# A change to a kernel

A Trainium2 kernel in raw Bass. Each change is traced through the code before it is run; then its result is given, and at the end why.

## The inputs

From the reference program:

~~~python
kernel_name = 'mk_macaron_d1_jaxref_r8_41a1f5'
~~~

The reference program's inputs, by name, type and shape:

~~~text
L0_attn_hidden_states: float32 [2, 512, 256]
L0_attn_Wq: float32 [256, 2048]
L0_attn_Wk: float32 [256, 2048]
L0_attn_Wv: float32 [256, 2048]
L0_attn_conv_q: float32 [4, 1, 2048]
L0_attn_conv_k: float32 [4, 1, 2048]
L0_attn_conv_v: float32 [4, 1, 2048]
L0_attn_Wb: float32 [256, 16]
L0_attn_Wfa: float32 [256, 128]
L0_attn_Wfb: float32 [128, 2048]
L0_attn_Wga: float32 [256, 128]
L0_attn_Wgb: float32 [128, 2048]
L0_attn_A_log: float32 [1, 1, 16, 1]
L0_attn_dt_bias: float32 [2048]
L0_attn_rms_scale: float32 [128]
L0_attn_Wo: float32 [2048, 256]
L0_ffn_W_base: float32 [256, 256]
L0_ffn_b_base: float32 [256]
L0_ffn_A_s: float32 [256, 16]
L0_ffn_B_s: float32 [16, 256]
L0_ffn_A_r: float32 [6, 256, 16]
L0_ffn_B_r: float32 [6, 16, 256]
L0_ffn_W_router: float32 [256, 6]
L0_ffn_b_router: float32 [6]
~~~

## The kernel

This version passes the check below. Parts that the changes do not touch are left out, as marked.

~~~python
from contextlib import ExitStack
import numpy as np
import concourse.bass as bass
from concourse import mybir
ALU = mybir.AluOpType
ACT = mybir.ActivationFunctionType
F32 = mybir.dt.float32
U8 = mybir.dt.uint8
AX = mybir.AxisListType
ds = bass.ds
P = 128
B, S, HID = 2, 512, 256
H, D = 16, 128
TAPS = 4
E, R, TOP = 6, 16, 2
T = B * S
C = 64
QUARTER = P // 4
NCH = S // C
KT = HID // P
G = 4
NG = H // G
UN = G * P
HU = UN // 2
LEVELS = [1 << l for l in range(C.bit_length() - 1)]
# ... lines 26 to 34 stand in the diff
ITEMS = G * B
HALF = NCH // 2
UC = G * C
HC = UC // 2
TT0, NMAT0, AQ0 = 0, 1, NL + 1
L_BANK = (7, 3, 0, 0, 6, 1)
Y_BANK = (None, 3, 4, 1, 5, 4)
TM_BANK = (None, 0, 3, 4, 5)
TT_BANK = (None, 7, 0, 6, 4, 2)
T0_BANK, DG_BANK, KT_BANK, VR_BANK, U_BANK, O_BANK, OT_BANK, WO_BANK = 0, 2, 6, 7, 3, 0, 4, 6
Q_BANK, K_BANK, NN_BANK, V_BANK, F_BANK, GT_BANK = 1, 5, 6, 7, 2, 4
FRONT_BANKS = (0, 3, 4)
TURN_BANKS = ((0, 2), (1, 3)), ((0, 2), FRONT_BANKS[0:2]), ((1, 2), (0, 4))
LOW_BANKS = (4, 5), (3, 5)
HW_BANKS = (6, 7), (7, 6)
S_BANK = 6
NCK = NG * NCH
PW = S // 2
def build(nc, a, out):
    ctx = ExitStack()
    with ctx:
        def sb(name, shape):
            return ctx.enter_context(nc.sbuf_tensor(name, shape, F32))
        def sems(names):
            return [ctx.enter_context(nc.semaphore(x)) for x in names.split()]
        psum = ctx.enter_context(nc.psum_tensor("psum", [P, 8, 512], F32))
        bank = [psum[:, i] for i in range(8)]
        ident = sb("ident", [P, P])
        id64 = sb("id64", [P, UC])
        ones = sb("ones", [P, P])
# ... lines 65 to 71 stand in the diff
        sq = sb("sq", [P, 2, UN])
        rr = sb("rr", [P, 2, UN])
# ... lines 74 to 81 stand in the diff
        w_a = sb("w_a", [P, KT, RW + E])
        w_b = sb("w_b", [NROW, HID])
        w_base = sb("w_base", [P, KT, HID])
        brow = sb("brow", [P, E])
        below = sb("below", [P, E * E])
        x = sb("x", [P, NCH, HID])
        gate = sb("gate", [P, 2, G * D])
        hT = sb("hT", [P, KT, T])
        st = sb("st", [P, 5, NCH])
        lg = sb("lg", [P, NCH, E])
        gt = sb("gt", [P, NCH, E])
        rk = sb("rk", [P, NCH, E])
        beats = sq[:, 0, 0:2 * HALF * E * E].rearrange("p (a c e f) -> p a c e f", a=2, c=HALF, e=E)
        sm = sb("sm", [P, 3, NCH])
        faT = sb("faT", [P, T])
        gaT = sb("gaT", [P, NCH, B, C])
        btok = sb("btok", [P, NCH, H])
        gw = sb("gw", [P, 3, KT, G * D])
        gfb = sb("gfb", [P, G * D])
        ggb = sb("ggb", [P, 2, G * D])
        gwo = sb("gwo", [P, 2, G, HID])
        qkv = sb("qkv", [P, 3, G, B, S])
        scratch = qkv[:, 2].rearrange("p g b s -> p (g b s)")
        hn = scratch[:, 0:NCH * HID].rearrange("p (c d) -> p c d", c=NCH)
        hw = scratch[:, NCH * HID:NCH * (HID + NROW)].rearrange("p (c r) -> p c r", c=NCH)
        hwT = scratch[0:NROW, NCH * (HID + NROW):NCH * (HID + NROW + P)].rearrange("p (c r) -> p c r", c=NCH)
# ... lines 108 to 113 left out
        wbeta = flat_q[:, low_at + 2 * KT * D:low_at + 2 * KT * D + KT * H].rearrange("p (k r) -> p k r", k=KT)
# ... lines 115 to 118 left out
        beta16 = gate[0:H, :, :].rearrange("p a n -> p (a n)")
        kq = sb("kq", [P, 2, 2, UN])
        ks = sb("ks", [P, 2, UN])
        bb = sb("bb", [P, 2, UN])
        beta_rows = nc.dram_tensor("beta_rows", (NG * NCH, UN), F32, kind="Internal").ap()
        kraw = sb("kraw", [P, 2, UN])
        tots = [None] + [sb(f"tot{h}", [P, UN // h])[:, :] for h in LEVELS[1:]]
        gamma = sb("gamma", [P, 2, UN // C])
        pairs = sb("pairs", [P, NL + 3, UC])
        tt = pairs[:, TT0:TT0 + 2]
        nmat = pairs[:, NMAT0:NMAT0 + NL]
        aq = pairs[:, AQ0:AQ0 + 2]
        fmat = sb("fmat", [P, NL - 1, UC])
        state = sb("state", [P, B, UN])
        ssq = sb("ssq", [P, 3, G])
        mhalf = sb("mhalf", [P, G])
        eps_sum = sb("eps_sum", [P, G])
        in_x = sems("in_x_first in_x_second")
        in_small, in_ffn, in_low, stored = sems("in_small in_ffn in_low stored")
        ident_ready, pool_chain, dve_chain, act_chain = sems("ident_ready pool_chain dve_chain act_chain")
        rows_done, chan_ready = sems("rows_done chan_ready")
        ln_centred, ln_rstd, ln_ready, ln_tr, hT_act, hT_dve = sems("ln_centred ln_rstd ln_ready ln_tr hT_act hT_dve")
        f_low, f_sub, f_exp, f_hw, f_hwT, f_hwTs, f_out, x_ready = sems("f_low f_sub f_exp f_hw f_hwT f_hwTs f_out x_ready")
        low_done, low_copied, beta_done, beta_exp, beta_ready, beta_turned, beta_copied = sems("low_done low_copied beta_done beta_exp beta_ready beta_turned beta_copied")
        pool_free, early_squared = sems("pool_free early_squared")
        wos_ready, rms_chain = sems("wos_ready rms_chain")
        in_beta = sems("in_beta_even in_beta_odd")
# ... lines 146 to 152 stand in the diff
            "decayed2 decayed3 decayed5 diag_done diag_ready f_done")
        gate_done, history_in, history_out, k_done, k_norm_ready, k_normed = sems(
            "gate_done history_in history_out k_done k_norm_ready k_normed")
        k_squared, kb_ready, kept0, kept1, kept2, kept4 = sems(
            "k_squared kb_ready kept0 kept1 kept2 kept4")
        kept5, kq_ready, kraw_ready, kst_done, kst_ready, level0_done = sems(
            "kept5 kq_ready kraw_ready kst_done kst_ready level0_done")
        level1_done, level2_done, level3_done, level4_done, level5_done, natural1_done = sems(
            "level1_done level2_done level3_done level4_done level5_done natural1_done")
        natural1_ready, natural2_done, natural2_ready, natural3_done, natural3_ready, natural4_done = sems(
            "natural1_ready natural2_done natural2_ready natural3_done natural3_ready natural4_done")
        natural4_ready, norm_done, norm_ln, o_done, og_ready, on_ready = sems(
            "natural4_ready norm_done norm_ln o_done og_ready on_ready")
        os_done, osq_ready, ot_done, ot_ready, q_done, q_norm_ready = sems(
            "os_done osq_ready ot_done ot_ready q_done q_norm_ready")
        q_normed, qraw_ready, r_done, rms_ready, s_done, sdec_ready = sems(
            "q_normed qraw_ready r_done rms_ready s_done sdec_ready")
        sp_ready, state_ready, summed2, summed3, summed4, summed5 = sems(
            "sp_ready state_ready summed2 summed3 summed4 summed5")
        t0_done, t0_ready, totals1_ready, totals2_ready, turned1_done, turned1_ready = sems(
            "t0_done t0_ready totals1_ready totals2_ready turned1_done turned1_ready")
        turned2_done, turned2_ready, turned3_done, turned3_ready, turned4_done, turned4_ready = sems(
            "turned2_done turned2_ready turned3_done turned3_ready turned4_done turned4_ready")
        turned5_done, turned5_ready, turned_cleared, u_done, us_ready, v_conv2_done = sems(
            "turned5_done turned5_ready turned_cleared u_done us_ready v_conv2_done")
        v_conv3_done, v_copied, v_done, v_tapped, vs_ready, wo_done = sems(
# ... lines 179 to 186 stand in the diff
        def normed(f, k):
            if f == 2 and k == 0:
                return early_hn
            return hn[:, tiles_of(k)]
        def by_batch(ap):
            return [ap[b].rearrange("(c i) d -> i c d", i=C) for b in range(B)]
        def chunk(buf, c):
            return buf[:, :, :, ds(c * C, C)]
        def gbi(ap):
            return ap.rearrange("p (g b i) -> p g b i", g=G, b=B)
        def gbi2(ap):
            return ap.rearrange("p a (m i) -> p a m i", i=C)
        def half_low(ap, h):
            return ap[:, :, h * PW:(h + 1) * PW]
        def two(ap):
            return ap.rearrange("p (b s) -> p b s", b=B)
        def head_of(i):
            return i // (2 * G) * G + i % G
        def half_of(ap, i):
            h = i // G % 2
            return ap[:, :, h * PW:(h + 1) * PW]
        def piece(t, i):
            return half_of(qkv[:, t, i % G], i)
        def tap_weight(t, tap, i):
            return chan[:, t * TAPS + tap, head_of(i):head_of(i) + 1]
# ... lines 212 to 246 left out
        def _(eng):
# ... lines 248 to 262 left out
            TH = TAPS * H
            for dst, src in (
# ... lines 265 to 267 left out
                    (rows2[TH:TH + H, :], a["dt_bias"].rearrange("(h d) -> h d", d=D)),
                    (rows2[TH + H:TH + H + 1, :], a["rms_scale"].rearrange("(a d) -> a d", a=1)),
                    (negA[:, :], a["A_log"].rearrange("a b h c -> (a b c) h").broadcast_to((P, H)))):
# ... lines 271 to 290 left out
            for g in range(NG):
                eng.dma_start(beta_rows[g * NCH:(g + 1) * NCH, :].rearrange("c (u m) -> u c m", u=G),
                              beta16[g * G:(g + 1) * G, :].rearrange("u (c m) -> u c m", c=NCH)).then_inc(beta_stored, 16)
            eng.wait_ge(beta_stored, 16 * NG)
            for n in range(NCK):
# ... lines 296 to 298 left out
                eng.dma_start(bb[:, n % 2], beta_rows[n:n + 1, :].broadcast_to((P, UN))).then_inc(in_beta[n % 2], 16)
                if c < G and g + 1 < NG:
                    eng.wait_ge(f_done, n + G + 1)
                    head_weights(g + 1, c)
                if c == G and 1 <= g < NG - 1:
                    eng.wait_ge(gate_done, NCH * g)
                    gate_weights(g + 1)
                    eng.wait_ge(wo_done, NCH * g)
                    output_weights(g + 1)
            for i in range(2):
                eng.wait_ge(x_ready, 3 + i)
                for b in range(B):
                    eng.dma_start(by_batch(out)[b][:, tiles_of(i), :],
                                  x[b * C:(b + 1) * C, tiles_of(i), :]).then_inc(stored, 16)
            eng.wait_ge(stored, 32 * B)
        def move_hT(f, kt, i):
            src = bank[TURN_BANKS[f][i][kt]]
            if f == 1:
                return (hT[:, kt].rearrange("p (b c i) -> p c b i", b=B, c=NCH)[:, tiles_of(i)],
                        src[:, :].rearrange("p (c b i) -> p c b i", b=B, c=HALF))
            return hT[:, kt, i * 512:(i + 1) * 512], src[:, :]
        def base_of(j, c):
            return bank[TURN_BANKS[2 * j][c // HALF][c % HALF // 2]][:, (c % 2) * HID:(c % 2 + 1) * HID]
        @block.gpsimd
        def _(eng):
            eng.memset(ones[:, :], 1.0)
# ... lines 325 to 331 stand in the diff
            eng.wait_ge(pool_chain, 1)
            eng.affine_select(out=ident[:, :], in_=ident[:, :], compare_op=ALU.not_equal, fill=1.0,
                              base=0, pattern=[[-1, P]], channel_multiplier=1).then_inc(ident_ready, 1)
            eng.memset(fmasks, 1.0)
            eng.memset(pairs[:, :, :], 0.0).then_inc(pool_chain, 1)
            eng.wait_ge(pool_chain, 2)
            for b in range(B):
                eng.tensor_copy(
                    id64[rows(b), :].rearrange("p (u i) -> p u i", u=G),
                    ident[rows(b), rows(b)].rearrange("p (o i) -> p o i", o=1).broadcast_to((C, G, C))).then_inc(pool_chain, 1)
                eng.wait_ge(pool_chain, 3 + b)
            def level_mask(l, base, step, mult):
                h = LEVELS[l]
                v = fmasks[:, l, :].rearrange("p (n t) -> p n t", t=h)
                return eng.affine_select(out=v, in_=v, compare_op=ALU.is_ge, fill=0.0, base=base,
                                         pattern=[[step, P // (2 * h)], [0, h]], channel_multiplier=mult)
            for l, h in enumerate(LEVELS):
                last = level_mask(l, 0, -2 * h, 1)
            last.then_inc(pool_chain, 1)
            eng.wait_ge(pool_chain, 5)
            for l, h in enumerate(LEVELS):
                level_mask(l, h - 1, 2 * h, -1)
            for l in range(1, NL):
                last = eng.tensor_copy(fmat[:, l - 1], id64[:, :])
            last.then_inc(pool_chain, 1)
# ... lines 357 to 372 left out
            def after(sem, count):
                if count > 0:
                    eng.wait_ge(sem, min(count, NCK))
            def block_totals(p, l, first=None):
                if l:
                    lower, upper = totals(l)
                    return eng.tensor_tensor(tots[l + 1], lower, upper, ALU.mult)
                lower, upper = first_pairs(first)
                return eng.tensor_tensor(tots[1].rearrange("p (m n) -> p m n", m=G * B), lower, upper, ALU.mult)
# ... lines 382 to 389 left out
            def slot(t):
                p, q = t % 2, 1 - t % 2
                im4 = t + 4
                nm1 = t + 1
# ... lines 394 to 401 left out
                    if n2 >= 27:
                        after(turned4_ready, n2 + 1)
                    clear_turned(p).then_inc(turned_cleared, 1)
                if 0 <= n0 < NCK:
                    after(turned_cleared, n0 - 1)
                    after(decayed2, n0)
                    after(totals1_ready, n0 + 1)
                    block_totals(p, 1).then_inc(totals2_ready, 1)
                if 0 <= n2 < NCK:
                    after(turned_cleared, n2 + 1)
                    after(osq_ready, n2 + 1)
                    eng.tensor_tensor(ssq[:, 1], ssq[:, 0], eps_sum[:, :], ALU.add).then_inc(rms_chain, 1)
                    eng.wait_ge(rms_chain, n2 + 1)
                    eng.tensor_tensor(ssq[:, 2], ssq[:, 1], mhalf[:, :], ALU.pow).then_inc(rms_ready, 1)
                if 0 <= im4 < NCK:
                    after(turned_cleared, im4 - 5)
                    if im4 <= 5:
                        after(v_conv3_done, im4)
                    history_in_of(im4).then_inc(history_in, 1)
                    after(turned_cleared, im4 - 5)
                    after(history_in, im4 + 1)
                    if im4 <= 5:
                        after(k_normed, im4 + 1)
                    if im4 <= 5:
                        after(v_copied, im4 + 1)
# ... lines 427 to 434 stand in the diff
                eng.wait_ge(turned_cleared, NCK - 2)
                eng.wait_ge(early_squared, 1)
                eng.tensor_tensor(st[:, 3, tiles_of(0)], st[:, 2, tiles_of(0)], eps_ln[:, :], ALU.add).then_inc(pool_chain, 1)
                eng.wait_ge(pool_chain, 10)
                eng.tensor_tensor(st[:, 4, tiles_of(0)], st[:, 3, tiles_of(0)], mhalf[:, 0:HALF], ALU.pow).then_inc(ln_rstd, 1)
            for t in range(-5, NCK):
                slot(t)
            early_inverse()
            eng.wait_ge(ln_rstd, 5)
            for t in range(NCK, NCK + 2):
                slot(t)
        @block.scalar
        def _(eng):
            chain = [0]
            def link(ins):
                chain[0] += 1
                ins.then_inc(act_chain, 1)
                eng.wait_ge(act_chain, chain[0])
            def ln_scales(f, k):
                i = tiles_of(k)
                eng.wait_ge(ln_centred, 2 * f + k + 1)
                for c in range(k * HALF, (k + 1) * HALF):
                    last = eng.activation(junk[:, c], hn[:, c], ACT.Square, accum_out=st[:, 2, c:c + 1])
                link(last)
                link(eng.activation(st[:, 3, i], st[:, 2, i], ACT.Ln, bias=eps[:, 1:2], scale=1.0 / HID))
                eng.activation(st[:, 4, i], st[:, 3, i], ACT.Exp, scale=-0.5).then_inc(ln_rstd, 1)
# ... lines 461 to 463 left out
            def ffn_exponent(j, i):
                eng.wait_ge(f_sub, 2 * j + i + 1)
                eng.activation(gt[:, tiles_of(i), :], lg[:, tiles_of(i), :], ACT.Exp).then_inc(f_exp, 1)
# ... lines 467 to 470 left out
            eng.preload_act_table_set(LN_EXP)
# ... lines 472 to 477 left out
            link(eng.activation(negA[:, :], negA[:, :], ACT.Exp))
            link(eng.activation(negA[:, :], negA[:, :], ACT.Copy, scale=-1.0))
# ... lines 480 to 493 left out
            def beta_exponent():
                eng.wait_ge(beta_done, 1)
                eng.activation(btok[:, :, :].rearrange("p c h -> p (c h)"), bank[FRONT_BANKS[2]][:, 0:NCH * H], ACT.Exp,
                               scale=-1.0).then_inc(beta_exp, 1)
            def beta_copies():
                for i in range(2):
                    eng.wait_ge(beta_turned, i + 1)
                    eng.activation(beta16[:, i * HALF * P:(i + 1) * HALF * P], bank[FRONT_BANKS[i]][0:H, :], ACT.Copy,
                                   scale=-1.0).then_inc(beta_copied, 1)
            def after(sem, count):
                if count > 0:
                    eng.wait_ge(sem, min(count, NCK))
            loaded = [LN_EXP]
            def table(name):
                if loaded[0] != name:
                    eng.preload_act_table_set(name)
                    loaded[0] = name
# ... lines 511 to 516 left out
            def inverse_norm(t):
                for h in range(2):
                    last = eng.activation(rr[rows(h), t], rl[rows(t)], ACT.Exp, scale=-0.5)
                return last
            def decay_state(p, n):
                for b in range(B):
                    for u in range(G if (n + 1) % NCH else 1):
                        last = eng.activation(unit(sdec[:, b], u), unit(state[:, b], u), ACT.Copy,
                                              scale=gamma[:, p, u * B + b:u * B + b + 1])
                return last
            def square_output():
                for u in range(G):
                    last = eng.activation(unit(osq, u), unit(bank[O_BANK], u), ACT.Square, accum_out=ssq[:, 0, u:u + 1])
                return last
            def scale_output():
                for u in range(G):
                    last = eng.activation(unit(og, u), unit(og, u), ACT.Copy, scale=ssq[:, 2, u:u + 1])
                return last
            def slot(t):
# ... lines 536 to 538 left out
                nm1 = t + 1
# ... lines 540 to 544 left out
                if 0 <= im4 < NCK:
                    after(vs_ready, im4 - 4)
                    eng.activation(piece(2, im4), two(bank[V_BANK]), ACT.Copy, scale=tap_weight(2, TAPS - 1, im4)).then_inc(v_tapped, 1)
# ... lines 548 to 551 left out
                    if n2 >= 31:
                        after(o_done, n2 + 1)
                    square_output().then_inc(osq_ready, 1)
                    if n2 == NCK - 1:
                        ln_move(2, 0)
                    decay_state(p, n2).then_inc(sdec_ready, 1)
                if 0 <= n1 < NCK:
                    after(turned3_done, n1 + 1)
                    copy_turned(q, 3).then_inc(turned3_ready, 1)
                if 0 <= n2 < NCK:
                    after(og_ready, n2 + 1)
                    after(rms_ready, n2 + 1)
                    scale_output().then_inc(on_ready, 1)
                if 0 <= n1 < NCK:
                    after(natural4_done, n1 + 1)
                    copy_natural(4).then_inc(natural4_ready, 1)
                if 0 <= im4 < NCK:
                    if im4 == 0:
                        ln_move(1, 1)
                        decay_low(0)
                    if im4 == 1:
                        gate_low(0)
                        decay_low(1)
                    if im4 == 2:
                        gate_low(1)
                        beta_exponent()
# ... lines 578 to 599 stand in the diff
                if 0 <= im5 < NCK:
                    if im5 <= 4:
                        after(q_done, im5 + 1)
                    eng.activation(sq[:, 0], bank[Q_BANK][:, :], ACT.Square)
                    if im5 <= 6:
                        after(k_done, im5 + 1)
                    eng.activation(sq[:, 1], bank[K_BANK][:, :], ACT.Square).then_inc(k_squared, 1)
                if 0 <= n1 < NCK:
                    after(kst_done, n1 + 1)
                    eng.activation(kst, bank[KT_BANK][:, :], ACT.Copy).then_inc(kst_ready, 1)
                    after(turned4_done, n1 + 1)
                    copy_turned(q, 4).then_inc(turned4_ready, 1)
                if 0 <= im4 < NCK:
                    table(LN_EXP)
                    after(sp_ready, im4 + 1)
                    eng.activation(half_of(dec[:, im4 % G], im4), two(sp), ACT.Exp, scale=negA[:, head_of(im4):head_of(im4) + 1]).then_inc(dec_ready, 1)
                if 0 <= n1 < NCK:
                    after(r_done, n1 + 1)
                    eng.activation(rs, bank[VR_BANK][:, :], ACT.Copy)
                if 0 <= n0 < NCK:
                    after(natural1_done, n0 + 1)
                    copy_natural(1).then_inc(natural1_ready, 1)
                if 0 <= im5 < NCK:
                    table(LN_EXP)
                    if im5 <= 4:
                        after(norm_done, im5 + 1)
                    eng.activation(rl, bank[NN_BANK][:, :], ACT.Ln, bias=eps[:, 0:1]).then_inc(norm_ln, 1)
# ... lines 627 to 629 left out
                if 0 <= im5 < NCK:
                    table(LN_EXP)
# ... lines 632 to 636 left out
                if 0 <= n1 < NCK:
                    after(u_done, n1 + 1)
                    eng.activation(us, bank[U_BANK][:, :], ACT.Copy).then_inc(us_ready, 1)
                if 0 <= im5 < NCK:
                    table(LN_EXP)
                    inverse_norm(1).then_inc(k_norm_ready, 1)
                if 0 <= nm1 < NCK:
                    table(SILU_TANH)
                    after(conv3_done, nm1 + 4)
                    eng.activation(gbi(kraw[:, 0]), chunk(qkv[:, 1], nm1 % NCH), ACT.Silu).then_inc(kraw_ready, 1)
                if 0 <= n0 < NCK:
                    table(SILU_TANH)
                    after(gate_done, n0 + 1)
                    eng.wait_ge(beta_stored, 16 * NG)
                    eng.activation(gate[:, n0 % 2], bank[GT_BANK][:, :], ACT.Tanh, scale=0.5)
# ... lines 652 to 660 left out
                if 0 <= nm1 < NCK:
                    table(SILU_TANH)
                    eng.activation(gbi(kraw[:, 1]), chunk(qkv[:, 0], nm1 % NCH), ACT.Silu).then_inc(qraw_ready, 1)
                if 0 <= n0 < NCK:
                    table(SILU_TANH)
                    eng.activation(gbi(vs), chunk(qkv[:, 2], n0 % NCH), ACT.Silu).then_inc(vs_ready, 1)
# ... lines 667 to 670 left out
            for c in range(HALF):
                last = eng.activation(early_junk[:, c], early_hn[:, c], ACT.Square, scale=float(HID) ** -0.5,
# ... lines 673 to 676 left out
            table(LN_EXP)
# ... lines 678 to 685 left out
        def _(eng):
# ... lines 687 to 726 left out
            nrow2 = TAPS * H + H + 1
# ... lines 728 to 749 left out
            def beta_columns():
                for b in range(B):
                    for c in range(NCH):
                        for kt in range(KT):
                            last = eng.matmul(bank[FRONT_BANKS[2]][b * C:(b + 1) * C, c * H:(c + 1) * H],
# ... lines 755 to 757 left out
            def beta_turn():
                eng.wait_ge(beta_ready, 1)
                for c in range(NCH):
                    last = eng.transpose(bank[FRONT_BANKS[c // HALF]][0:H, (c % HALF) * P:(c % HALF + 1) * P], btok[:, c, :], ident[:, :])
                    if c % HALF == HALF - 1:
                        last.then_inc(beta_turned, 1)
            def after(sem, count):
                if count > 0:
                    eng.wait_ge(sem, min(count, NCK))
# ... lines 767 to 772 left out
            def decay_columns(i):
                hh, h = i % G, i // G % 2
                return eng.matmul(two(bank[F_BANK]), gfb[:, hh * D:(hh + 1) * D],
# ... lines 776 to 861 left out
            def solve(p):
                for u in range(G):
                    for b in range(B):
                        last = eng.matmul(unit(bank[U_BANK], u)[rows(b), :], cell(tt[:, p], b, u), unit(rs, u)[rows(b), :],
                                          start=True, stop=True)
                return last
            def queries_new(p):
                for u in range(G):
                    for b in range(B):
                        last = eng.matmul(unit(bank[O_BANK], u)[rows(b), :], cell(aq[:, p], b, u), unit(us, u)[rows(b), :],
                                          start=False, stop=True, skip_group_check=True)
                return last
            def new_state(n):
                for u, b in cells((n + 1) % NCH):
                    last = eng.matmul(unit(bank[S_BANK + b], u), unit(kst, u)[rows(b), :], unit(us, u)[rows(b), :],
# ... lines 877 to 882 left out
            def turn_values():
                for u in range(G):
                    last = eng.matmul(unit(bank[VR_BANK], u), unit(vs, u), ident[:, :], start=(u == 0), stop=False,
                                      is_transpose=True, skip_group_check=True)
                return last
            def turn_output():
                for u in range(G):
                    last = eng.transpose(unit(bank[OT_BANK], u), unit(og, u), ident[:, :])
                return last
            def project_output(n):
                for u in range(G):
                    last = eng.matmul(bank[WO_BANK][:, 0:HID], unit(oT, u), gwo[:, n // NCH % 2, u, :],
                                      start=(u == 0), stop=(u == G - 1))
                return last
            def slot(t):
# ... lines 898 to 939 left out
                    after(v_tapped, n0 + 5)
                    level_products(p, 0).then_inc(level0_done, 1)
                if 0 <= n1 < NCK:
                    if n1 >= 31:
                        after(kept4, n1 + 1)
                    inverse_turned(q, 3).then_inc(turned3_done, 1)
                    after(natural3_ready, n1 + 1)
                    inverse_y(4).then_inc(y4_done, 1)
                if 0 <= im4 < NCK:
                    if im4 == 0:
                        ln_turn(1, 1)
                        eng.wait_ge(in_low, 16 * N_LOW)
                        low_rank(wfa, 0, 2)
                        eng.wait_ge(low_copied, 1)
                    if im4 == 1:
                        ln_turned(1, 1)
                        low_rank(wga, 0, 0)
                        low_rank(wfa, 1, 2)
                    if im4 == 2:
                        low_rank(wga, 1, 1)
                        eng.wait_ge(low_copied, 3)
                        beta_columns()
                    if im4 == 3:
                        eng.wait_ge(low_copied, 4)
                        beta_turn()
# ... lines 965 to 972 stand in the diff
                    after(kept5, im5 - 5)
                    if im5 <= 4:
                        after(q_normed, im5)
                    columns(im5, 0, Q_BANK).then_inc(q_done, 1)
                if 0 <= n0 < NCK:
                    after(kept0, n0 + 1)
                    first_natural(p).then_inc(t0_done, 1)
                if 0 <= n1 < NCK:
                    after(summed4, n1 + 1)
                    after(turned3_ready, n1 + 1)
                    inverse_natural(q, 4).then_inc(natural4_done, 1)
                if 0 <= n2 < NCK:
                    if n2 >= 31:
                        after(x_added, n2)
                    new_state(n2).then_inc(s_done, 1)
                if 0 <= n1 < NCK:
                    after(natural4_ready, n1 + 1)
                    inverse_y(5).then_inc(y5_done, 1)
                if 0 <= n0 < NCK:
                    level_products(p, 1).then_inc(level1_done, 1)
                if 0 <= im5 < NCK:
                    if im5 <= 4:
                        after(k_normed, im5)
                    columns(im5, 1, K_BANK).then_inc(k_done, 1)
                if 0 <= n2 < NCK:
# ... lines 998 to 1016 left out
                if 0 <= n0 < NCK:
                    after(decayed1, n0 + 1)
# ... lines 1019 to 1069 left out
        def _(eng):
# ... lines 1071 to 1075 left out
            def ln_centre(f, k):
                i = tiles_of(k)
                link(eng.tensor_reduce(st[:, 0, i], x[:, i, :], AX.X, ALU.add))
                link(eng.tensor_scalar(st[:, 1, i], st[:, 0, i], 1.0 / HID, None, ALU.mult))
                eng.tensor_tensor(normed(f, k), x[:, i, :], spread(st[:, 1, i], HID), ALU.subtract).then_inc(ln_centred, 1)
            def ln_scale(f, k):
                i = tiles_of(k)
                eng.wait_ge(ln_rstd, 2 * f + k + 1)
                eng.tensor_tensor(normed(f, k), normed(f, k), spread(st[:, 4, i], HID), ALU.mult).then_inc(ln_ready, 1)
# ... lines 1085 to 1089 left out
            def ffn_logits(j, i):
                s = tiles_of(i)
                eng.wait_ge(f_low, 2 * j + i + 1)
                link(eng.tensor_tensor(lg[:, s, :], low_of(j, i)[:, :, RW:RW + E],
                                       brow[:, :].rearrange("p (o e) -> p o e", o=1).broadcast_to((P, HALF, E)), ALU.add))
                link(eng.tensor_reduce(sm[:, 0, s], lg[:, s, :], AX.X, ALU.max))
                eng.tensor_tensor(lg[:, s, :], lg[:, s, :], spread(sm[:, 0, s], E), ALU.subtract).then_inc(f_sub, 1)
            def ffn_gates(j, i):
                s = tiles_of(i)
                eng.wait_ge(f_exp, 2 * j + i + 1)
                link(eng.tensor_reduce(sm[:, 1, s], gt[:, s, :], AX.X, ALU.add))
                link(eng.reciprocal(sm[:, 2, s], sm[:, 1, s]))
                link(eng.tensor_tensor(gt[:, s, :], gt[:, s, :], spread(sm[:, 2, s], E), ALU.mult))
# ... lines 1103 to 1107 left out
                link(eng.tensor_tensor(beats[:, 1], beats[:, 1], lower, ALU.mult))
                link(eng.tensor_tensor(beats[:, 0], beats[:, 0], beats[:, 1], ALU.max))
                link(eng.tensor_reduce(rk[:, s, :], beats[:, 0], AX.X, ALU.add))
                link(eng.scalar_tensor_tensor(out=gt[:, s, :], in0=rk[:, s, :], scalar=float(TOP), in1=gt[:, s, :],
                                              op0=ALU.is_lt, op1=ALU.mult))
                eng.memset(hw[:, s, RW:NROW], 1.0)
                eng.tensor_copy(hw[:, s, 0:R], low_of(j, i)[:, :, 0:R])
                eng.tensor_tensor(
                    hw[:, s, R:RW].rearrange("p c (e r) -> p c e r", e=E),
                    low_of(j, i)[:, :, R:RW].rearrange("p c (e r) -> p c e r", e=E),
                    gt[:, s, :].rearrange("p c (e o) -> p c e o", o=1).broadcast_to((P, HALF, E, R)), ALU.mult).then_inc(f_hw, 1)
            def ffn_add(j, k):
                for i in range(2 * k, 2 * k + 2):
                    eng.wait_ge(f_out, NCH // 2 * j + i + 1)
                    v = x[:, 2 * i:2 * i + 2, :].rearrange("p c d -> p (c d)")
                    last = eng.scalar_tensor_tensor(out=v, in0=bank[TURN_BANKS[2 * j][k][i % 2]][:, :], scalar=0.5, in1=v,
                                                    op0=ALU.mult, op1=ALU.add)
                last.then_inc(x_ready, 1)
                eng.wait_ge(x_ready, 2 * j + k + 1)
            def output_scale(g):
                eng.wait_ge(in_wo[g % 2], 16 * (g // 2) + 16)
                eng.tensor_scalar(gwo[:, g % 2], gwo[:, g % 2], rmsc[:, :], -0.5 * float(D) ** 0.5, ALU.mult, ALU.mult).then_inc(wos_ready, 1)
            eng.memset(psum[:, :, 0:UC], 0.0)
            for k in range(2):
                eng.wait_ge(in_x[k], 16 * B)
                ln_centre(0, k)
            for k in range(2):
                ln_scale(0, k)
            for k in range(2):
                ln_move(0, k)
            flat = chan[:, :, :].rearrange("p r h -> p (r h)")
            nrow2 = TAPS * H + H
            eng.wait_ge(rows_done, 1)
            eng.tensor_copy(flat[:, 0:P], bank[6][:, 0:P])
# ... lines 1142 to 1148 stand in the diff
            ffn_gates(0, 0)
            ffn_logits(0, 1)
            ffn_gates(0, 1)
            for k in range(2):
                ffn_add(0, k)
                ln_centre(1, k)
            ln_scale(1, 0)
            ln_move(1, 0)
            ln_scale(1, 1)
            def beta_inverse():
                eng.wait_ge(beta_exp, 1)
                link(eng.tensor_scalar(btok[:, :, :], btok[:, :, :], 1.0, None, ALU.add))
                eng.reciprocal(btok[:, :, :], btok[:, :, :]).then_inc(beta_ready, 1)
            def after(sem, count):
                if count > 0:
                    eng.wait_ge(sem, min(count, NCK))
            def conv(tap, i):
                for t in range(2):
                    src = pad[:, t, :, tap:tap + PW]
                    if tap == 0:
                        last = eng.tensor_scalar(piece(t, i), src, tap_weight(t, 0, i), None, ALU.mult)
                    else:
                        last = eng.scalar_tensor_tensor(out=piece(t, i), in0=src, scalar=tap_weight(t, tap, i),
                                                        in1=piece(t, i), op0=ALU.mult, op1=ALU.add)
                return last
            def conv_v(tap, i):
                return eng.scalar_tensor_tensor(out=piece(2, i), in0=pad[:, 2, :, tap:tap + PW], scalar=tap_weight(2, tap, i),
                                                in1=piece(2, i), op0=ALU.mult, op1=ALU.add)
            def inverse_sum(l):
                h = LEVELS[l]
                lower = [half(v, h, 0) for v in (fmat[:, l - 1], id64[:, :])]
                return eng.tensor_tensor(lower[0], lower[1], blocks(bank[Y_BANK[l]][:, 0:HC], h), ALU.add)
            def update_state(n):
                if n % NCH == NCH - 1:
                    return eng.memset(state[:, :, :], 0.0)
                return eng.tensor_tensor(state[:, :, :], sdec[:, :, :], psum[:, S_BANK:S_BANK + 2], ALU.add)
            def add_output(n):
                return eng.tensor_tensor(x[:, n % NCH, :], x[:, n % NCH, :], bank[WO_BANK][:, 0:HID], ALU.add)
            def decays(p, l, first=None):
                h = LEVELS[l]
                if l:
                    lower, upper = totals(l)
                    nb = HU // h
                    eng.tensor_tensor(half(kq[:, p], h, 1), half(kq[:, p], h, 1),
                                      lower.rearrange("p (a n o) -> p a n o", a=1, o=1).broadcast_to((P, 2, nb, h)), ALU.mult)
                    last = eng.tensor_tensor(half(ks[:, p], h, 0), half(ks[:, p], h, 0), spread(upper, h), ALU.mult)
                    if l == 1:
                        return last
                    return eng.tensor_tensor(tots[l + 1] if l < NL - 1 else gamma[:, p], lower, upper, ALU.mult)
                gb = G * B
                lower, upper = first_pairs(first)
                kq_u = kq[:, p].rearrange("p a (m n t) -> p a m n t", m=gb, t=2)[:, :, :, :, 1]
                ks_l = ks[:, p].rearrange("p (m n t) -> p m n t", m=gb, t=2)[:, :, :, 0]
                eng.tensor_tensor(kq_u, kq_u, lower.rearrange("p (a m) n -> p a m n", a=1).broadcast_to((P, 2, gb, C // 2)),
                                  ALU.mult)
                return eng.tensor_tensor(ks_l, ks_l, upper, ALU.mult)
            def keep_pairs(p, l):
                h = LEVELS[l]
                o = pair(NMAT0 + l if l else TT0 + p, AQ0 + p)
                mask = masks[:, l].rearrange("p (a n t) -> p a n t", a=2, t=h)
                return eng.copy_predicated(half(o, h, 1), mask,
                                           bank[L_BANK[l]][:, 0:UC].rearrange("p (a n t) -> p a n t", a=2, t=h))
            def slot(t):
                p, q = t % 2, 1 - t % 2
                im5 = t + 5
                im4 = t + 4
                nm1 = t + 1
                n0 = t
                n1 = t - 1
                n2 = t - 2
                if 0 <= im4 < NCK:
                    after(conv0_done, im4 + 1)
                    conv(1, im4).then_inc(conv1_done, 1)
                    if im4 == 0:
# ... lines 1223 to 1230 stand in the diff
                    after(level2_done, n0 + 1)
                    keep_pairs(p, 2).then_inc(kept2, 1)
                    decays(p, 2).then_inc(decayed2, 1)
                if 0 <= im4 < NCK:
                    after(conv1_done, im4 + 1)
                    conv(2, im4).then_inc(conv2_done, 1)
                    conv_v(1, im4).then_inc(v_conv2_done, 1)
                if 0 <= n0 < NCK:
                    after(level3_done, n0 + 1)
                    keep_pairs(p, 3)
                    after(y2_done, n0 + 1)
                    inverse_sum(2).then_inc(summed2, 1)
                    decays(p, 3).then_inc(decayed3, 1)
                if 0 <= im4 < NCK:
                    after(conv2_done, im4 + 1)
                    conv(3, im4).then_inc(conv3_done, 1)
                if 0 <= n2 < NCK:
                    if n2 < NCK - 1:
                        after(wo_done, n2 + 1)
                        add_output(n2).then_inc(x_added, 1)
                if 0 <= im5 < NCK:
                    after(conv3_done, im5)
                    after(q_norm_ready, im5 + 1)
                    if im5 <= 6:
                        after(history_out, im5)
                    eng.tensor_tensor(pad[:, 0, :, TAPS - 1:], two(bank[Q_BANK]), two(rr[:, 0]), ALU.mult).then_inc(q_normed, 1)
# ... lines 1257 to 1260 left out
                if 0 <= im5 < NCK:
                    after(k_norm_ready, im5 + 1)
                    eng.tensor_tensor(pad[:, 1, :, TAPS - 1:], two(bank[K_BANK]), two(rr[:, 1]), ALU.mult).then_inc(k_normed, 1)
                if 0 <= nm1 < NCK:
                    after(kraw_ready, nm1 + 1)
                    eng.wait_ge(in_beta[q], 16 * (nm1 // 2) + 16)
                    eng.tensor_tensor(ks[:, q], kraw[:, 0], bb[:, q], ALU.mult).then_inc(kb_ready, 1)
# ... lines 1268 to 1273 left out
                if 0 <= nm1 < NCK:
                    after(os_done, nm1 - 1)
                    after(qraw_ready, nm1 + 1)
                    eng.tensor_tensor(gbi2(kq[:, q]), gbi2(kraw[:, :, :]), spread_pair(chunk(dec, nm1 % NCH)), ALU.mult).then_inc(kq_ready, 1)
                    after(diag_done, nm1 + 1)
                    eng.tensor_tensor(aq[:, q], id64[:, :], bank[DG_BANK][:, 0:UC], ALU.mult).then_inc(diag_ready, 1)
# ... lines 1280 to 1283 left out
                if 0 <= nm1 < NCK:
                    after(level0_done, nm1 + 1)
                    decays(q, 0, chunk(dec, nm1 % NCH))
                if 0 <= n1 < NCK:
                    after(osq_ready, n1 + 1)
                    eng.scalar_tensor_tensor(out=og, in0=gate[:, n1 % 2], scalar=1.0, in1=bank[O_BANK][:, :], op0=ALU.add, op1=ALU.mult).then_inc(og_ready, 1)
                if 0 <= nm1 < NCK:
                    after(diag_ready, nm1 + 1)
# ... lines 1292 to 1313 left out
                if 0 <= nm1 < NCK:
                    after(level1_done, nm1 + 1)
                    keep_pairs(q, 1).then_inc(kept1, 1)
                    decays(q, 1).then_inc(decayed1, 1)
# ... lines 1318 to 1346 left out
def kernel(**inputs):
# ... lines 1348 to 1353 left out
    for name in _INS:
        v = _np.ascontiguousarray(inputs[name])
        arrays[f"in_{name}"] = v
        short = _PRE.get(name) or name.split("_", 2)[2]
# ... lines 1358 to 1362 left out
~~~

## The check

Each version is built for the chip and then run in the instruction-level simulator with its race detector on. The run must end, and the outputs must be finite and agree with the reference within bounds. A version can fail by a data race, a semaphore race, a deadlock, NaN or inf, wrong values, a read of memory that it has not written, or a refusal by the build. The simulator fills memory that was never written with NaN and refuses most reads of bytes that still belong to an earlier tile.

## Change 1, to the kernel above

~~~diff
--- before.py
+++ after.py
@@ -26,9 +26,9 @@
 NL = len(LEVELS)
 LN_EXP = "natural_log_exp_and_others"
 SILU_TANH = "silu_and_others"
+SOFTPLUS = "softplus"
 EPS_L2, EPS_RMS, EPS_LN = 1e-6, 1e-5, 1e-5
 SCALE = float(D) ** -0.5
-SOFT_MAX = 40.0
 RW = (1 + E) * R
 NROW = RW + 1
 DT = 3 * TAPS
@@ -65,7 +65,7 @@
         masks = ctx.enter_context(nc.sbuf_tensor("masks", [P, NL, HU], U8))
         eps = sb("eps", [P, 2])
         eps_ln = sb("eps_ln", [P, HALF])
-        rs, us, osq, og, oT, kst, vs, zc, sp = (sb(x, [P, UN])[:, :] for x in "rs us osq og oT kst vs zc sp".split())
+        rs, us, osq, og, oT, kst, vs, sp = (sb(x, [P, UN])[:, :] for x in "rs us osq og oT kst vs sp".split())
         sdec = sb("sdec", [P, B, UN])
         tmat = sb("tmat", [P, UC])[:, :]
         rows1, rows2 = rs[:, 0:P], rs[:, P:2 * P]
@@ -74,8 +74,6 @@
         rl = sb("rl", [P, UN])[:, :]
         pad = sb("pad", [P, 3, B, TAPS - 1 + PW])
         hist = sb("hist", [P, G, 3, B, TAPS - 1])
-        clip = sb("clip", [P, H])
-        soft_max = sb("soft_max", [P, 1])
         chan = sb("chan", [P, DT + 1, H])
         rmsc = sb("rmsc", [P, 1])
         negA = sb("negA", [P, H])
@@ -146,7 +144,7 @@
         in_gate = sems("in_gate_even in_gate_odd")
         in_wo = sems("in_wo_even in_wo_odd")
         in_w = sems("in_w0 in_w1 in_w2 in_w3")
-        beta_stored, clip_ready = sems("beta_stored clip_ready")
+        beta_stored, = sems("beta_stored")
         conv0_done, conv1_done, conv2_done, conv3_done, dec_ready, decayed1 = sems(
             "conv0_done conv1_done conv2_done conv3_done dec_ready decayed1")
         decayed2, decayed3, decayed5, diag_done, diag_ready, f_done = sems(
@@ -179,8 +177,6 @@
             "v_conv3_done v_copied v_done v_tapped vs_ready wo_done")
         x_added, y1_done, y2_done, y3_done, y4_done, y5_done = sems(
             "x_added y1_done y2_done y3_done y4_done y5_done")
-        z_clipped, z_exp, z_ln = sems(
-            "z_clipped z_exp z_ln")
         block = ctx.enter_context(nc.Block())
         def tiles_of(i):
             return slice(i * HALF, (i + 1) * HALF)
@@ -325,7 +321,6 @@
             for i, v in enumerate((EPS_L2, EPS_LN)):
                 eng.memset(eps[:, i:i + 1], v)
             eng.memset(mhalf[:, :], -0.5)
-            eng.memset(soft_max[:, :], SOFT_MAX)
             eng.memset(eps_ln[:, :], EPS_LN)
             eng.memset(eps_sum[:, :], EPS_RMS * D / (SCALE * SCALE))
             eng.memset(ident[:, :], 0.0).then_inc(pool_chain, 1)
@@ -427,8 +422,7 @@
                     eng.tensor_copy(hist[:, im4 % G], pad[:, :, :, PW:]).then_inc(history_out, 1)
                 if 0 <= nm1 < NCK:
                     after(turned_cleared, nm1 - 2)
-                    if nm1 >= 29:
-                        after(decayed1, nm1)
+                    after(decayed1, nm1)
                     after(dec_ready, nm1 + 4)
                     block_totals(q, 0, chunk(dec, nm1 % NCH)).then_inc(totals1_ready, 1)
             def early_inverse():
@@ -578,22 +572,16 @@
                     if im4 == 3:
                         beta_copies()
                     if im4 == 0:
-                        eng.wait_ge(clip_ready, 1)
-                    if im4 <= 4:
-                        after(f_done, im4 + 1)
-                    eng.activation(zc, bank[F_BANK][:, :], ACT.Relu, bias=clip[:, head_of(im4):head_of(im4) + 1], scale=-1.0).then_inc(z_clipped, 1)
-                    table(LN_EXP)
-                    after(z_clipped, im4 + 1)
-                    eng.activation(zc, zc, ACT.Exp, bias=soft_max[:, :], scale=-1.0).then_inc(z_exp, 1)
+                        eng.wait_ge(chan_ready, 1)
+                    table(SOFTPLUS)
+                    after(f_done, im4 + 1)
+                    eng.activation(sp, bank[F_BANK][:, :], ACT.Softplus,
+                                   bias=chan[:, DT, head_of(im4):head_of(im4) + 1]).then_inc(sp_ready, 1)
                 if 0 <= n0 < NCK:
                     if n0 <= 0:
                         after(t0_done, n0 + 1)
                     after(y5_done, n0)
                     eng.activation(tmat, bank[T0_BANK][:, 0:UC], ACT.Copy).then_inc(t0_ready, 1)
-                if 0 <= im4 < NCK:
-                    table(LN_EXP)
-                    after(z_exp, im4 + 1)
-                    eng.activation(sp, zc, ACT.Ln, bias=1.0).then_inc(z_ln, 1)
                 if 0 <= n2 < NCK:
                     after(ot_done, n2 + 1)
                     eng.activation(oT, bank[OT_BANK][:, :], ACT.Copy).then_inc(ot_ready, 1)
@@ -965,8 +953,7 @@
                     if im4 == 4:
                         eng.wait_ge(low_copied, 3)
                     after(diag_ready, im4 - 3)
-                    if im4 <= 3:
-                        after(sp_ready, im4)
+                    after(sp_ready, im4)
                     decay_columns(im4).then_inc(f_done, 1)
                 if 0 <= im5 < NCK:
                     eng.wait_ge(in_w[im5 % G], 64 * (im5 // (2 * G)) + 64)
@@ -1142,7 +1129,6 @@
             eng.tensor_copy(flat[:, P:P + nrow2], bank[7][:, 0:nrow2])
             eng.tensor_copy(rmsc[:, :], bank[7][:, nrow2:nrow2 + 1]).then_inc(chan_ready, 1)
             eng.wait_ge(chan_ready, 1)
-            eng.tensor_scalar(clip[:, :], chan[:, DT, :], -1.0, SOFT_MAX, ALU.mult, ALU.add).then_inc(clip_ready, 1)
             eng.wait_ge(in_ffn, 16 * N_FFN)
             eng.wait_ge(pool_free, 1)
             ffn_logits(0, 0)
@@ -1223,8 +1209,6 @@
                         ln_move(1, 1)
                     if im4 == 2:
                         beta_inverse()
-                    after(z_ln, im4 + 1)
-                    eng.scalar_tensor_tensor(out=sp, in0=bank[F_BANK][:, :], scalar=chan[:, DT, head_of(im4):head_of(im4) + 1], in1=sp, op0=ALU.add, op1=ALU.max).then_inc(sp_ready, 1)
                 if 0 <= n0 < NCK:
                     after(y1_done, n0 + 1)
                     inverse_sum(1)
~~~

### Trace

1. The diff in order.
- Adds the set name `SOFTPLUS = "softplus"`, drops `SOFT_MAX`.
- Drops buffers `zc`, `clip`, `soft_max`.
- Drops semaphores `clip_ready`, `z_clipped`, `z_exp`, `z_ln`; `beta_stored, = sems("beta_stored")` unpacks a list of one.
- Pool: drops one memset; `after(decayed1, nm1)` becomes unconditional.
- ACT: Relu, Exp, Ln on `zc` become one `ACT.Softplus` from F_BANK (2) to `sp`, incrementing `sp_ready`; waits are `chan_ready` at im4 = 0 and `f_done` always.
- PE: `after(sp_ready, im4)` becomes unconditional before `decay_columns`.
- DVE: drops the `clip` op, the wait `after(z_ln, im4 + 1)`, and the op that read bank 2 and wrote `sp`.

2. Values. The old chain: relu(40 - b - F), then exp(40 - that) = exp(min(F + b, 40)), then ln(1 + .), then max with F + b. That is softplus(F + b). The new instruction computes func(scale * in + bias) with bias `chan[:, DT, head]`, a [P, 1] operand. Same function, same operand layout. `chan` is written by DVE before `chan_ready`, which ACT awaits at im4 = 0.

3. Table sets. Does `table(SOFTPLUS)` leave Exp with the wrong set? At im4 = 2 `beta_exponent()` uses Exp before `table(SOFTPLUS)`; slot t = -3 ended in LN_EXP, since nm1 = -2 runs no Silu. Later, `table(LN_EXP)` precedes the `dec` Exp. The Square and Copy between are cheap functions; the Trainium skill's ScalarE page says cheap functions are in every set. Whether a set has the exact name "softplus" the Trainium skill does not say; this stays a build risk.

4. `sp` reuse. Writer is Softplus on ACT; reader is the `dec` Exp on ACT, behind `after(sp_ready, im4 + 1)`. The next Softplus follows ACT's own wait `after(norm_ln, im5 + 1)`, whose increment ACT issues behind that Exp. No other engine touches `sp` now.

5. Bank 2. PE's `decay_columns(im4)` waits `after(sp_ready, im4)`, so the previous Softplus read is over, and `after(diag_ready, im4 - 3)`, so DVE's previous DG read is over. Can PE's diagonal product for nm1 land while Softplus reads F? Its inputs include `kraw[:, 1]`, which ACT writes with the `qraw_ready` increment, later in the same slot than the `dec` Exp that awaited `sp_ready`. The PE wait on `qraw_ready` is in left-out lines, but it is a plain data need. Bank 2 is ordered.

6. What did DVE's `sp_ready` give ACT? DVE progress into slot t. ACT's printed operations between that wait and `after(conv3_done, nm1 + 4)` are the `dec` Exp, `rs`, natural copy, `rl`, `rr`, `us`. `rr[:, 0]` is read by DVE's `q_normed` in slot t-1. For im5 <= 4 ACT awaits `q_done`, behind PE's `after(q_normed, im5)`. From im5 = 5, `f_done` in slot t follows `diag_ready` of slot t-1, which DVE issues after both norms. For `dec`, im4 = 8 (t = 4) overwrites half 0, last read at nm1 = 3 (t = 2); the `conv3_done` of slot 3 lies past it. Covered.

7. Pool. `block_totals(q, 0)` overwrites `tots[1]`, which DVE's `decays(q, 1)` of the previous slot read. The old cover was `dec_ready` behind DVE's `sp_ready`; the new explicit `after(decayed1, nm1)` replaces it: for nm1 = 5 it needs five increments, all from slots up to t = 3. Closed.

8. What did `z_ln` give DVE? ACT's progress in slot t up to the Ln. The ACT order in slot t is: `eng.activation(piece(2, im4), two(bank[V_BANK]), ACT.Copy, ...).then_inc(v_tapped, 1)`, then later Relu, Exp, Ln with `z_ln`. So `z_ln` at im4 + 1 also meant that `piece(2, im4)` had been written. Which DVE operation needs that?

9. `conv_v(1, im4)` has `in1=piece(2, im4)` and `out=piece(2, im4)`. It stands in DVE's slot under `after(conv1_done, im4 + 1)`. `conv1_done` is incremented by DVE's own `conv(1, im4)`, so it says nothing about ACT. The slot is printed from its start to this point: `after(conv0_done, ...)`, `conv(1)`, the im4 = 0 and im4 = 2 branches, formerly `after(z_ln, im4 + 1)`, the n0 blocks, `conv(2)`, `conv_v(1)`. None awaits `v_tapped`.

10. Steady trips. t = 4: im4 = 8, n0 = 4. PE does `after(v_tapped, n0 + 5)` = 9 = im4 + 1 before `level_products(p, 0)`, and DVE then waits `after(level2_done, n0 + 1)`, whose PE work is later. ACT's tap is ordered before `conv_v(1, 8)`. Last trip, t = 27: the same, with count 32.

11. First trips, n0 < 0, where those blocks are skipped.
- t = -4, im4 = 0: DVE does `ln_move(1, 1)`, which may await PE, not visibly ACT's tap.
- t = -3, im4 = 1: no branch of DVE runs; waits are `conv0_done >= 2` and `conv1_done >= 2`. ACT's tap of im4 = 1 may still be pending: nothing printed orders it.
- t = -2, im4 = 2: `beta_inverse()` waits `beta_exp`, which ACT issues after the tap. Covered.
- t = -1, im4 = 3: again nothing.

12. Could DVE's previous slot have learned it? In slot t-1 DVE awaits `k_norm_ready` for im5 = im4, which ACT issues in its slot t-1, before the tap at the top of ACT's slot t. So that wait does not cover it. A left-out wait on `v_tapped` at the end of DVE's previous slot is conceivable, but such a line is not seen. With DVE ahead, `conv_v(1, 1)` reads and writes `piece(2, 1)` while ACT's Copy writes it: a read-after-write and a write-after-write across engines with no semaphore.

13. Other uses of `z_ln` by DVE: `fmat`, `kq`, `ks` and `tots` writes hang on PE counts, and everything past `after(q_norm_ready, im5 + 1)` learns a later ACT point anyway. The `clip_ready` removal strands no wait.

14. Weighing. Arithmetic, bank 2, `sp`, `rr`, `dec` and `tots[1]` hold. The set name is an unresolved build risk. The strongest finding is the lost ACT to DVE order on `piece(2, im4)` for im4 = 1 and 3 (probably 0). The forecast is a data race reported in the opening slots, with a build refusal over the table set as the second possibility.

Verdict before the run: it fails with a data race (chance of passing: 17 in 100).

### Result

The version passed the check. It also gave the right result on a Trainium2 chip.

## Why change 1 passed

A near version failed with a data race:

~~~text
RaceCondition: Single-core race (core 0)
WRITE(tot2) without proper synchronization with prior op READ(tot2) which is DVE instruction #126, but this WRITE is only synchronized with DVE instructions through #121.
Prior Instruction I-17338 : DVE TensorTensor out=[dt.float32@kq_set+2:[[2048, 128], [4, 256], [1, 2]]] in=[dt.float32@kq_set+2:[[2048, 128], [4, 256], [1, 2]], dt.float32@tot2_set:[[256, 128], [0, 2], [2, 128], [0, 2]]] op=AluOpType.mult 
[cut]
~~~

From that version to this one:

~~~diff
--- before.py
+++ after.py
@@ -423,6 +423,5 @@
                 if 0 <= nm1 < NCK:
                     after(turned_cleared, nm1 - 2)
-                    if nm1 >= 29:
-                        after(decayed1, nm1)
+                    after(decayed1, nm1)
                     after(dec_ready, nm1 + 4)
                     block_totals(q, 0, chunk(dec, nm1 % NCH)).then_inc(totals1_ready, 1)
~~~

The place most easily broken is `tot2`, the buffer `tots[1]`. Pool's `block_totals(q, 0, ...)` overwrites it for nm1, while DVE's `decays(q, 1)` of the previous trip reads it.

In the passing kernel, ACT's `dec` Exp waited for `sp_ready`, which DVE incremented at the start of the same slot. So `after(dec_ready, nm1 + 4)` also told Pool that DVE had passed the previous `decays(q, 1)`. `if nm1 >= 29` added `decayed1` only once `dec_ready` is capped at 32 and no new `dec` is made.

The change moves `sp_ready` to ACT's own Softplus, so `dec_ready` no longer carries that DVE point. Part of what remains comes through `f_done`: PE's `after(diag_ready, im4 - 3)` reaches the previous slot's `diag_ready`, which DVE issues before `decays(q, 1)`.

The near version kept `if nm1 >= 29`. The message names a write of `tot2` against DVE's `kq` multiply, instruction #126, synchronized only through #121. The unconditional `after(decayed1, nm1)` supplies the edge: at nm1 = 5 it needs five increments, made by DVE in slots -1 to 3.

The rule is in the code and the message: a reader on another engine must be covered by a semaphore before the overwrite. The chip gave the right result in its own run.

The trace in hindsight. The end of step 12 and step 14 went wrong; steps 9 to 11, and the steady trips of step 10 in particular, hold as readings of the printed lines. Step 11 says of the tap and `conv_v(1, im4)` that "nothing printed orders it"; step 12 then closed with "no semaphore", and step 14 turned that into a lost order on `piece(2, im4)`. The pass reports no such race. What orders the pair is not printed, so its mechanism stays open; the slip was to take an edge not found for one absent.

The printed code did show that the search was incomplete: `conv_v` also reads `pad[:, 2]`, whose filling must be ordered, and neither the increment of `conv0_done` nor that of `v_copied` was traced to its engine.

Step 7 had already reached the deciding place. It named the old cover, `dec_ready` behind DVE's `sp_ready`, and its count of five increments by slot 3 is right. That was an edge the change both removed and visibly restored, and step 14 gave it one word. Step 3 left the name "softplus" open as a build risk; the build accepted it.

To carry over. When a semaphore's increment moves to another engine, list every wait that relied on the old engine's progress through it, such as Pool's on `dec_ready`, and find the wait that now supplies each. An edge that cannot be traced in print is unresolved, not a proven race.
